# A change to a kernel

A Trainium2 kernel in Tile for eight cores. Each change is traced through the code before it is run; then its result is given, and at the end why.

## The inputs

From the reference program:

~~~python
kernel_name = 'mk_conv_seq_d4_conv_nchw512_2cd87b'
~~~

The reference program's inputs, by name, type and shape, before any split over the cores:

~~~text
x: bfloat16 [4, 512, 32, 32]
L0_conv_Wp: bfloat16 [1536, 512]
L0_conv_bp: bfloat16 [1536]
L0_conv_Wo: bfloat16 [512, 512]
L0_conv_bo: bfloat16 [512]
L1_conv_wq: bfloat16 [64, 512]
L1_conv_bq: bfloat16 [64]
L1_conv_wk: bfloat16 [64, 512]
L1_conv_bk: bfloat16 [64]
L1_conv_wv: bfloat16 [512, 512]
L1_conv_bv: bfloat16 [512]
L1_conv_gamma: bfloat16 [1]
L2_conv_norm_w: bfloat16 [512]
L2_conv_w_qkv: bfloat16 [1536, 512]
L2_conv_b_qkv: bfloat16 [1536]
L2_conv_w_proj: bfloat16 [512, 512]
L2_conv_b_proj: bfloat16 [512]
L3_conv_norm_w: bfloat16 [512]
L3_conv_norm_b: bfloat16 [512]
L3_conv_qkv_w: bfloat16 [1536, 512]
L3_conv_qkv_b: bfloat16 [1536]
L3_conv_proj_w: bfloat16 [512, 512]
L3_conv_proj_b: bfloat16 [512]
~~~

## The kernel

This version passes the check below. Parts that the changes do not touch are left out, as marked.

~~~python
import math
from concourse import bass, mybir
from concourse.masks import make_identity
from concourse.replica_groups import get_cc_xor_peer_info
F32 = mybir.dt.float32
BF = mybir.dt.bfloat16
AF = mybir.ActivationFunctionType
ALU = mybir.AluOpType
AX = mybir.AxisListType
POOL = mybir.EngineType.Pool
SP = mybir.EngineType.SP
PE = mybir.EngineType.PE
ACT = mybir.EngineType.Activation
DVE = mybir.EngineType.DVE
NARM = 512
ds = bass.ds
def input_shard_spec():
    return {}
def _bits(m):
    return bin(m).count("1")
def safe_path(tc, ins, outs):
    nc = tc.nc
    V, S, G, T = nc.vector, nc.scalar, nc.gpsimd, nc.tensor
# ... lines 24 to 30 left out
    ):
        def bank(shape, dt=F32):
            return psM.tile(shape, dt, name="smm")
        ident = cp.tile([128, 128], BF, name="sident")
        make_identity(nc, ident[:])
        ones = cp.tile([128, 128], BF, name="sones")
        V.memset(ones[:], 1.0)
        mean_c = cp.tile([128, 128], BF, name="smean")
        V.memset(mean_c[:], 1.0 / 512)
        eps = cp.tile([128, 1], F32, name="seps")
        V.memset(eps[:], 1e-5)
        gmat = cp.tile([128, 128], F32, name="sgmat")
# ... lines 43 to 47 left out
        def transposed(src, n, blocks, dst, p=128):
            pt = bank([128, blocks, n], BF)
            for b in range(blocks):
                T.transpose(pt[:, b, :], src(b), ident[0:n, 0:n])
            V.tensor_copy(dst, pt[:])
        def weight(name, rows):
            dst = cp.tile([128, 4, rows], BF, name="s" + name)
            for i in range(0, rows, 128):
                n = min(128, rows - i)
                nat = wp.tile([128, 512], BF, name="snat")
                ld(out=nat[0:n, :], in_=ins[name][i:i + n, :])
                transposed(lambda b: nat[0:n, b * 128:(b + 1) * 128], n, 4, dst[:, :, i:i + n])
            return dst
        def column(name, n, p=128):
            row = wp.tile([24, 128], BF, name="srow")
            ld(out=row[0:n, 0:p], in_=ins[name][:].rearrange("(a p) -> a p", p=p))
            pt = bank([p, n], BF)
            T.transpose(pt[:], row[0:n, 0:p], ident[0:n, 0:n])
            dst = cp.tile([p, n], F32, name="s" + name)
            V.tensor_copy(dst[:], pt[:])
            return dst
        def spread(name, lo, n, p=128):
            dst = cp.tile([p, n], BF, name="s" + name + "_s")
            ld(out=dst[:], in_=ins[name][lo:lo + n].partition_broadcast(p))
            return dst
# ... lines 73 to 83 left out
        def project(w, cols, src, half, n=128):
            ps = bank([n, 512])
            for b in range(4):
                mm(ps[:], lhsT=w[:, b, cols], rhs=src[:, b, half * 512:(half + 1) * 512], start=b == 0, stop=b == 3)
            return ps
        def tokens(src, nt, w, n):
            ps = bank([128, n])
            for b in range(4):
                mm(ps[:], lhsT=src[:, b, nt * 128:(nt + 1) * 128], rhs=w(b), start=b == 0, stop=b == 3)
            return ps
        def attend(q, k, v, n, dv, sc, dst):
            for qt in range(8):
                s = psS.tile([128, 1024], F32, name="ss")
# ... lines 97 to 100 left out
                mx = wp.tile([128, 1], F32, name="smx")
                V.tensor_reduce(mx[:], s[:], axis=AX.X, op=ALU.max)
                V.tensor_scalar_mul(mx[:], mx[:], -sc)
                p = wp.tile([128, 1024], BF, name="sp")
                den = wp.tile([128, 1], F32, name="sden")
                S.activation(p[:], s[:], AF.Exp, scale=sc, bias=mx[:], accum_out=den[:])
                V.reciprocal(den[:], den[:])
                pT = wp.tile([128, 8, 128], BF, name="spT")
# ... lines 109 to 114 left out
        def softplus(dst, src, bias, per_row, shape):
            x = wp.tile([128, 512], F32, name="sx")[0:shape[0], 0:shape[1]]
            e = wp.tile([128, 512], F32, name="se")[0:shape[0], 0:shape[1]]
            t = wp.tile([128, 512], F32, name="st")[0:shape[0], 0:shape[1]]
# ... lines 119 to 131 left out
        with tc.For_i(0, 4) as bi:
            xa = cp.tile([128, 4, 1024], BF, name="sxa")
            xb = cp.tile([128, 4, 1024], BF, name="sxb")
            xn = cp.tile([128, 4, 1024], BF, name="sxn")
            q = cp.tile([128, 4, 1024], BF, name="sq")
            k = cp.tile([128, 4, 1024], BF, name="sk")
            v = cp.tile([128, 8, 512], BF, name="sv")
            att = cp.tile([128, 8, 512], BF, name="satt")
            attT = cp.tile([128, 4, 1024], BF, name="sattT")
            ld(out=xa[:], in_=xr[:, ds(bi, 1), :, :].rearrange("p b t n -> p (b t) n"))
            def residual(w, bias, src, dst):
                for nt in range(8):
                    transposed(lambda b: att[:, nt, b * 128:(b + 1) * 128], 128, 4, attT[:, :, nt * 128:(nt + 1) * 128])
                for o in range(4):
                    for half in range(2):
                        hs = slice(half * 512, (half + 1) * 512)
                        ps = project(w, slice(o * 128, (o + 1) * 128), attT, half)
                        V.scalar_tensor_tensor(dst[:, o, hs], ps[:], bias[:, o:o + 1], src[:, o, hs], op0=ALU.add, op1=ALU.add)
# ... lines 150 to 162 left out
            kf = cp.tile([128, 8, 64], BF, name="skf")
# ... lines 164 to 171 left out
            kv = cp.tile([64, 512], BF, name="skv")
# ... lines 173 to 176 left out
            ksum = cp.tile([64, 1], F32, name="sksum")
            V.tensor_copy(ksum[:], pk[:])
            kden = cp.tile([64, 64], BF, name="skden")
            V.tensor_scalar(kden[:], ones[0:64, 0:64], ksum[:], 1e-6, op0=ALU.mult, op1=ALU.add)
            qf = cp.tile([64, 1024], BF, name="sqf")
            for half in range(2):
# ... lines 183 to 187 left out
                rd = wp.tile([64, 512], F32, name="srd")
                V.reciprocal(rd[:], pd[:])
                V.tensor_tensor(qf[:, hs], qf[:, hs], rd[:], op=ALU.mult)
            gt = cp.tile([128, 8], F32, name="sgt")
# ... lines 192 to 201 left out
            for half in range(2):
# ... lines 203 to 212 left out
                r = wp.tile([128, 512], F32, name="sr")
# ... lines 214 to 217 left out
            def qkv(w, bias, bias_r):
                for t, dst in ((0, q), (1, k)):
                    for o in range(4):
                        for half in range(2):
                            ps = project(w, slice(t * 512 + o * 128, t * 512 + (o + 1) * 128), xn, half)
                            V.tensor_scalar_add(dst[:, o, half * 512:(half + 1) * 512], ps[:], bias[:, 4 * t + o:4 * t + o + 1])
                for nt in range(8):
                    ps = tokens(xn, nt, lambda b: w[:, b, 1024:1536], 512)
                    V.tensor_tensor(v[:, nt, :], ps[:], bias_r[:], op=ALU.add)
# ... lines 227 to 229 left out
            st = cp.tile([128, 4, 2], F32, name="sst")
# ... lines 231 to 235 left out
            gs = cp.tile([128, 4, 2], F32, name="sgs")
            V.tensor_copy(gs[:], pg[:])
            ga = cp.tile([128, 2, 4], F32, name="sga")
# ... lines 239 to 253 left out
def kernel(tc, ins, outs):
    nc = tc.nc
    pid = nc.partition_id()
# ... lines 257 to 259 left out
    V, S, G, T = nc.vector, nc.scalar, nc.gpsimd, nc.tensor
    mm = T.matmul
    def after(ins, earlier):
        tc.add_manual_dep(ins.ins, earlier.ins.name, mybir.DependencyInfo(
            mybir.DependencyClass.NoSync, mybir.DependencyReason.DATA), reason="issue order")
        return ins
    def vec1(name):
        return ins[name][:]
    with tc.sbuf_pool(name="flags", bufs=1) as fp:
        flags = fp.tile([128, 8], F32, name="flags")
        V.memset(flags[:], 1.0)
        cnt = fp.tile([1, 1], mybir.dt.int32, name="cnt")
# ... lines 272 to 277 left out
        ):
            S.preload_act_table_set("natural_log_exp_and_others")
            rs_r = cp.tile([128, 2, 512], BF, name="rs_r")
            sx_r = cp.tile([128, 8], F32, name="sx_r")
            kx_r = cp.tile([128, 4, 64], BF, name="kx_r")
            sk_r = cp.tile([64, 1], F32, name="sk_r")
            AB = cp.tile([128, 8, 10, 64], BF, name="AB")
            x2_r = cp.tile([128, 4, 512], BF, name="x2_r")
            rk_r = cp.tile([128, 8], F32, name="rk_r")
            u_r = cp.tile([128, 4, 512], BF, name="u_r")
            x3_r = cp.tile([128, 4, 512], BF, name="x3_r")
            st_r = cp.tile([128, 4, 2], F32, name="st_r")
            r3_r = cp.tile([128, 4, 2, 256], BF, name="r3_r")
            fin = cp.tile([128, 4, 7, 2, 256], BF, name="fin")
            shared = [t[:] for t in (rs_r, sx_r, kx_r, sk_r, AB, x2_r, rk_r, u_r, x3_r, st_r, r3_r)]
            vb3 = cp.tile([128, 2], BF, name="vb3")
            vb3_r = cp.tile([128, 2], BF, name="vb3_r")
            shared += [fin[:], flags[:], vb3_r[:]]
            xr = ins["x"][:, :, :, :].rearrange("b (t p) h w -> p b t (h w)", p=128)
            x_own = cp.tile([128, 4, 512], BF, name="x_own")
            x_oth = cp.tile([128, 4, 512], BF, name="x_oth", tag="xo")
            wn0 = cp.tile([128, 6, 512], BF, name="wn0", tag="wn")
# ... lines 300 to 303 left out
            vq = cp.tile([2, 128], BF, name="vq")
# ... lines 305 to 308 left out
            woT = cp.tile([128, 4, 512], BF, name="woT", tag="woT")
            wqkT = cp.tile([128, 4, 128], BF, name="wqkT")
            wvT = cp.tile([128, 4, 512], BF, name="wvT", tag="wvT")
            w3T = cp.tile([128, 4, 6, 128], BF, name="w3T")
            wp3T = cp.tile([128, 4, 256], BF, name="wp3T")
# ... lines 314 to 324 left out
            with tc.collective(replica_groups=[list(range(8))], shared_outs=shared, sems=32) as cc:
                sem_i = [0]
                def next_sem():
                    sem_i[0] += 1
                    return cc.sems[sem_i[0] - 1]
                sent = next_sem()
                n_sent = [0]
                def pair_send(pairs, local=False):
                    sem = next_sem()
                    n_sent[0] += 16 * len(pairs) * local
                    for arm in tc.SwitchCoreId([POOL], n=NARM):
                        pi = get_cc_xor_peer_info(arm.logical, 1, node_id_4=arm.node_id_4)
                        for d, s in pairs:
                            cc.remote_dma(d, s, remote_sem=sem, local_sem=sent if local else None, pid=pi.peer_pid,
                                          routing_id=pi.peer_routing_id, dma_engine_mask=pi.peer_dma_mask)
                    cc.wait_inc(sem, 16 * len(pairs), acquire=[d for d, _ in pairs])
                ident = cp.tile([128, 128], BF, name="ident")
                make_identity(nc, ident[:])
                ones_c = cp.tile([128, 128], BF, name="ones_c")
                V.memset(ones_c[:], 1.0 / 512)
                ones_b = cp.tile([128, 128], BF, name="ones_b")
                V.memset(ones_b[:], 1.0)
                gmat = cp.tile([128, 128], F32, name="gmat")
# ... lines 348 to 352 left out
                warm = psP.tile([128, 512], F32, name="pp")
                for _ in range(36):
                    mm(warm[:, 0:128], lhsT=ones_b[:], rhs=ones_b[:], start=True, stop=True)
                vt = cp.tile([64, 128], BF, name="vt")
# ... lines 357 to 359 left out
                def vrow(r0, src, n):
                    ld(out=vt[r0:r0 + n, :], in_=src)
                def rows(name):
                    return vec1(name).rearrange("(a p) -> a p", p=128)
# ... lines 364 to 378 left out
                w2q = cp.tile([128, 4, 512], BF, name="w2q", tag="w2q")
                w2v = cp.tile([128, 4, 512], BF, name="w2v", tag="w2v")
                w2ks = cp.tile([128, 4, 64], BF, name="w2ks")
                wps = cp.tile([64, 512], BF, name="wps")
                wbs = cp.tile([128, 64], BF, name="wbs")
# ... lines 384 to 389 left out
                bkr = cp.tile([128, 64], BF, name="bkr")
                G.memset(bkr[:], 0.0)
                ld(out=bkr[0:1, :], in_=vec1("L1_conv_bk").rearrange("(a p) -> a p", a=1))
                bv1 = cp.tile([64, 512], BF, name="bv1")
                ld(out=bv1[:], in_=vec1("L1_conv_bv").partition_broadcast(64))
                gam = cp.tile([128, 1], BF, name="gam")
                ld(out=gam[:], in_=vec1("L1_conv_gamma").partition_broadcast(128))
                def bank(shape, dt=F32, pool=psM):
                    return pool.tile(shape, dt, name="mm" if pool is psM else "pp")
                def keep(n, last):
                    pw = bank([128, 512], F32, psP)
                    for _ in range(n):
                        last = after(mm(pw[:], lhsT=ones_b[:], rhs=woT[:, 0, :], start=True, stop=True), last)
                def transpose4(src_blocks, pool=psM):
                    pt = bank([128, 4, 128], BF, pool)
                    for i, s in enumerate(src_blocks):
                        T.transpose(pt[:, i, :], s, ident[:])
                    return pt
                wT0 = cp.tile([128, 4, 3, 4, 64], BF, name="wT0", tag="wT")
                qT = [cp.tile([128, 2, 512], BF, name=f"qT{j}", tag=f"q{j}") for j in range(2)]
                kT = [cp.tile([128, 2, 512], BF, name=f"kT{j}", tag=f"k{j}") for j in range(2)]
                v_sb = cp.tile([128, 8, 4, 65], BF, name="v_sb", tag="v")
                V.memset(v_sb[:, :, :, 64:65], 1.0)
                onef = cp.tile([128, 1], F32, name="onef")
                V.memset(onef[:], 1.0)
                vec = cp.tile([128, 64], F32, name="vec")
                vecb = cp.tile([128, 64], BF, name="vecb")
                vqc = cp.tile([128, 2], F32, name="vqc")
                xh = [x_own, x_oth]
                def wt0_tile(i):
                    pt = transpose4([wn0[:, i, b * 128:(b + 1) * 128] for b in range(4)], psP if i > 2 else psM)
                    for s in range(2):
                        h, t = divmod(2 * i + s, 3)
                        V.tensor_copy(wT0[:, :, t, h, :], pt[:, :, s * 64:(s + 1) * 64])
                def l0_qk(j, t, half):
                    ps = bank([128, 512])
                    for b in range(4):
                        mm(ps[:], lhsT=wT0[:, b, t, 2 * j:2 * j + 2, :], rhs=xh[half][:, b, :], start=b == 0, stop=b == 3)
                    if t == 0:
                        V.tensor_scalar_add(qT[j][:, half, :], ps[:], vqc[:, j:j + 1])
                    else:
                        V.tensor_copy(kT[j][:, half, :], ps[:])
                def l0_v(nt):
                    ps = bank([128, 256])
                    half, o = divmod(nt, 4)
                    for b in range(4):
                        mm(ps[:], lhsT=xh[half][:, b, o * 128:(o + 1) * 128], rhs=wT0[:, b, 2, :, :], start=b == 0, stop=b == 3)
                    V.tensor_copy(v_sb[:, nt, :, 0:64], ps[:].rearrange("p (h d) -> p h d", h=4))
# ... lines 438 to 442 left out
                den0 = cp.tile([128, 8, 4], F32, name="den0")
                rs_s = cp.tile([128, 2, 512], BF, name="rs_s", tag="rs")
                rs_o = cp.tile([128, 2, 512], BF, name="rs_o", tag="ro")
                def l0_scores(j, half):
                    pT = wp.tile([128, 8, 2, 512], BF, name="pT", bufs=3)
                    for kt in range(8):
                        s = psS.tile([128, 2, 512], F32, name="s")
                        kh, ko = divmod(kt, 4)
                        for h in range(2):
                            hs = slice(h * 64, (h + 1) * 64)
                            mm(s[:, h, :], lhsT=kT[j][hs, kh, ko * 128:(ko + 1) * 128], rhs=qT[j][hs, half, :], start=True, stop=True)
                        S.activation(pT[:, kt, :, :], s[:], AF.Exp, scale=0.125)
                    return pT
                def l0_av(j, half, pT):
                    rq = wp.tile([128, 4, 128], BF, name="rq")
# ... lines 458 to 490 left out
                ab = cp.tile([128, 10, 64], BF, name="ab")
                G.memset(ab[:, 8:10, :], 0.0)
                wpsT = cp.tile([128, 4, 64], BF, name="wpsT")
# ... lines 494 to 520 left out
                A = cp.tile([128, 4, 8, 64], BF, name="A", tag="w2v")
                kor = cp.tile([1, 2, 8, 64], BF, name="kor")
# ... lines 523 to 529 left out
                am = cp.tile([128, 4], F32, name="am")
# ... lines 531 to 538 left out
                bo = cp.tile([128, 4], F32, name="bo")
                V.tensor_tensor(bo[:], pbo[:, 0:4], vec[:, V_BO:V_BO + 4], op=ALU.add)
                qb3 = cp.tile([128, 2], F32, name="qb3")
# ... lines 542 to 553 left out
                kb = cp.tile([128, 4], BF, name="kb")
                ob = cp.tile([128, 4], F32, name="ob")
# ... lines 556 to 559 left out
                km = cp.tile([128, 1], F32, name="km")
# ... lines 561 to 563 left out
                x1 = cp.tile([128, 4, 512], BF, name="x1", tag="x1")
                sx = cp.tile([128, 8], F32, name="sx")
                xT = cp.tile([128, 4, 512], BF, name="xT", tag="sq")
                chunks = [(0, rs_o[:, 0, :]), (2, rs_r[:, 0, :]), (3, rs_r[:, 1, :]), (1, rs_o[:, 1, :])]
                px = [None] * 4
                for ct in (0, 2):
                    px[ct] = psS.tile([128, 2, 512], F32, name="s")[:, 0, :]
# ... lines 571 to 577 left out
                kf = cp.tile([128, 4, 64], BF, name="kf")
                qfb = cp.tile([64, 512], BF, name="qfb")
                spk = cp.tile([128, 512], F32, name="spk", tag="rb")[:, 0:256]
                kfx = cp.tile([128, 4, 64], BF, name="kfx")
                sk = cp.tile([64, 1], F32, name="sk")
                skf = cp.tile([64, 1], F32, name="skf")
                skb = cp.tile([64, 64], BF, name="skb")
                kv = cp.tile([64, 512], BF, name="kv")
                qn = cp.tile([64, 512], BF, name="qn")
                gt = cp.tile([128, 12], F32, name="gt")
                gg = cp.tile([128, 4], F32, name="gg")
                pb = cp.tile([128, 2], F32, name="pb")
                eps2 = cp.tile([128, 1], F32, name="eps2")
                G.memset(eps2[:], 1e-5)
                x2 = cp.tile([128, 6, 512], BF, name="x2", tag="wn")[:, 0:4, :]
                sc2 = 512.0 ** -0.5
                with tc.manual_schedule(engines={PE, ACT, DVE}):
                    def warm_up(n):
                        pw = bank([128, 512], F32, psP)
                        for _ in range(n):
                            mm(pw[:], lhsT=ones_b[:], rhs=woT[:, 0, :], start=True, stop=True)
# ... lines 599 to 607 left out
                    mx1 = wp.tile([128, 4, 256], BF, name="mx1", bufs=1)
                    pskf = bank([128, 256])[:]
                    mm(pskf.rearrange("p (a b) -> p a b", a=4), lhsT=ones_b[:], rhs=bkr[:].unsqueeze(1).to_broadcast([128, 4, 64]), start=True, stop=False)
                    psq = psS.tile([128, 2, 512], F32, name="s")[0:64, 0, :]
                    ptx = psS.tile([128, 2, 4, 256], BF, name="s")
# ... lines 613 to 631 left out
                    qe = wp.tile([128, 512], F32, name="tt")[0:64]
# ... lines 633 to 669 left out
                    rn = cp.tile([128, 512], F32, name="rn", tag="rb")[0:64]
# ... lines 671 to 679 left out
                    pv2 = [psS.tile([128, 2, 512], F32, name="s")[:, 0, :] if ct % 2 else bank([128, 512])[:] for ct in range(4)]
# ... lines 681 to 683 left out
                    for ct in (0, 2, 1, 3):
                        if ct % 2:
                            t_ = wp.tile([128, 512], BF, name="tt")
# ... lines 687 to 691 left out
                    sq = cp.tile([128, 4, 512], BF, name="sq", tag="sq")
                    psm, psb = bank([128, 512]), bank([128, 512])
                    u_o = cp.tile([128, 4, 512], BF, name="u_o", tag="w2q")
                    ups = [psS.tile([128, 2, 512], F32, name="s") for _ in range(2)]
                    def l2_u(b):
                        for nt in range(4):
                            mm(ups[nt // 2][:, nt % 2, :], lhsT=x2[:, b, nt * 128:(nt + 1) * 128], rhs=AB[:, :, 4 + b, :], start=b == 0, stop=b == 3)
                    def l2_mean(b):
                        mm(psm[:], lhsT=ones_c[:], rhs=x2[:, b, :], start=b == 0, stop=b == 3)
# ... lines 701 to 715 left out
                    rb = cp.tile([128, 512], F32, name="rb", tag="rb")
# ... lines 717 to 725 left out
                    rbx = wp.tile([1, 2, 512], BF, name="rbx", tag="mx1", bufs=1)
# ... lines 727 to 729 left out
                    rt = cp.tile([128, 4], F32, name="rt")
                    rk = cp.tile([128, 8], F32, name="rk")
                    def l2_rt():
                        for nt in range(4):
                            for n, t_ in enumerate((rbh, rbl)):
                                mm(pst[:, nt:nt + 1], lhsT=t_[:, nt * 128:(nt + 1) * 128], rhs=ones_b[0:1, 0:1], start=n == 0, stop=n == 1)
                        V.tensor_copy(rt[:], pst[:, 0:4])
                        V.tensor_scalar_mul(rk[:, 0:4], rt[:], sc2)
                        V.tensor_tensor(rk[:, 4:8], pst[:, 4:8], rk[:, 0:4], op=ALU.mult)
                        pair_send([(rk_r[:], rk[:])], True)
                    g = cp.tile([128, 4, 512], BF, name="g", tag="x1")
# ... lines 741 to 750 left out
                p2 = wp.tile([128, 8, 2, 512], BF, name="pT", bufs=3)[:, :, 0, :]
                pa = cp.tile([128, 4, 512], BF, name="pa", tag="sq")
                for kt in range(8):
                    kx_, rk_, o = (x2, rk, kt) if kt < 4 else (x2_r, rk_r, kt - 4)
                    s = psS.tile([128, 2, 512], F32, name="s")
# ... lines 756 to 765 left out
                den2 = wp.tile([1, 512], F32, name="den2", tag="mx1", bufs=1)
# ... lines 767 to 769 left out
                rden = cp.tile([128, 512], F32, name="rden", tag="rb")
# ... lines 771 to 773 left out
                gb = cp.tile([128, 1], F32, name="gb")
                gs = cp.tile([128, 4], F32, name="gs")
                sts = cp.tile([128, 4, 2], F32, name="sts")
                gv = cp.tile([128, 4], F32, name="gv")
                x3 = cp.tile([128, 4, 512], BF, name="x3", tag="xo")
                st = cp.tile([128, 4, 2], F32, name="st")
                xn = [cp.tile([128, 2, 512], BF, name=f"xn{b}", tag=f"xn{b}") for b in range(4)]
                sqj = cp.tile([128, 2, 512], BF, name="sqj", tag="rs")[:, 0]
                def l2_mm(o, kts):
                    for kt in kts:
                        ut, k = (u_o, kt) if kt < 4 else (u_r, kt - 4)
                        mm(l2_ps[o][:], lhsT=ut[:, k, o * 128:(o + 1) * 128], rhs=p2[:, kt, :], start=kt == 0, stop=kt == 7)
                def l2_tt(o):
                    tt[o] = wp.tile([128, 512], F32, name="tt")
                    V.tensor_tensor(tt[o][:], l2_ps[o][:], rden[:], op=ALU.mult)
                def l2_x3(o):
                    V.scalar_tensor_tensor(x3[:, o, :], tt[o][:], ob[:, o:o + 1], x2[:, o, :], op0=ALU.add, op1=ALU.add,
                                           accum_out=st[:, o, 0:1])
                    if o == 3:
                        pair_send([(x3_r[:, o, :], x3[:, o, :])], True)
                    S.activation(sqj, x3[:, o, :], AF.Square, accum_out=st[:, o, 1:2])
                    pair_send([(st_r[:, o, :], st[:, o, :])] + [(x3_r[:, o, :], x3[:, o, :])] * (o < 3), True)
                def gn_sums(b):
                    G.tensor_tensor(sts[:, b, :], st[:, b, :], st_r[:, b, :], op=ALU.add)
                    mm(psg[:, b, :], lhsT=gmat[:], rhs=sts[:, b, :], start=True, stop=True)
                def gn_var(b):
                    V.tensor_scalar(gv[:, b:b + 1], psg[:, b, 0:1], psg[:, b, 0:1], psg[:, b, 1:2], op0=ALU.mult, op1=ALU.subtract)
                    V.tensor_scalar_mul(gs[:, b:b + 1], psg[:, b, 0:1], -1.0)
                def gn_rstd(b):
                    S.activation(gv[:, b:b + 1], gv[:, b:b + 1], AF.Ln, scale=-1.0, bias=eps2[:])
                    S.activation(gv[:, b:b + 1], gv[:, b:b + 1], AF.Exp, scale=-0.5)
                def xn_dve(b, own):
                    src_, g_ = (x3, par) if own else (x3_r, oth)
                    V.tensor_scalar(xn[b][:, ds(g_, 1), :], src_[:, b, :].unsqueeze(1), gs[:, b:b + 1], gv[:, b:b + 1], op0=ALU.add, op1=ALU.mult)
                def xn_act(b):
                    S.activation(xn[b][:, ds(par, 1), :], x3[:, b, :].unsqueeze(1), AF.Identity, scale=gv[:, b:b + 1], bias=gb[:])
                q3 = [cp.tile([128, 2, 512], BF, name=f"q3{h}", tag=f"q{h}") for h in range(2)]
                k3 = [cp.tile([128, 2, 512], BF, name=f"k3{h}", tag=f"k{h}") for h in range(2)]
                v3 = cp.tile([128, 8, 2, 129], BF, name="v3", tag="v")
                V.memset(v3[:, :, :, 128:129], 1.0)
                def l3_qk(tiles, bs):
                    for b in bs:
                        for ps, cols in tiles:
                            for k, (h, t, half) in enumerate(cols):
                                mm(ps[:, k, :], lhsT=w3T[:, b, 2 * t + h, :], rhs=xn[b][:, half, :], start=b == 0, stop=b == 3)
                def l3_q_out(ps, half):
                    V.tensor_scalar_add(q3[0][:, half, :], ps[0][:], qb3[:, 0:1])
                    S.activation(q3[1][:, half, :], ps[1][:], AF.Identity, bias=qb3[:, 1:2])
                v_ins = []
                def l3_v(nt):
                    half, o = divmod(nt, 4)
                    ps = bank([128, 2, 128])
                    for b in range(4):
                        mm(ps[:], lhsT=xn[b][:, half, o * 128:(o + 1) * 128], rhs=w3T[:, b, 4:6, :], start=b == 0, stop=b == 3)
                    v_ins.append(V.tensor_copy(v3[:, nt, :, 0:128], ps[:]))
                den3 = cp.tile([128, 8, 2], F32, name="den3")
                r3_o = cp.tile([128, 4, 2, 256], BF, name="r3_o", tag="woT")
                fo = cp.tile([128, 4, 2, 256], BF, name="fo", tag="wvT")
                sc3 = 1.0 / math.sqrt(128.0)
                out = outs[0][:, :, :, :].rearrange("b (t p) h w -> p b t (h w)", p=128)
                def l3_scores(c, kks, pT):
                    half, o = divmod(c, 2)
                    qs = slice(o * 256, (o + 1) * 256)
                    for kk in kks:
                        s = psS.tile([128, 2, 2, 256], F32, name="s")
                        for u in range(2):
                            kh, ko = divmod(2 * kk + u, 4)
                            for h in range(2):
                                mm(s[:, u, h, :], lhsT=k3[h][:, kh, ko * 128:(ko + 1) * 128], rhs=q3[h][:, half, qs], start=True, stop=True)
                        S.activation(pT[:, 2 * kk:2 * kk + 2, :, qs], s[:], AF.Exp, scale=sc3)
                def av_scaled(av, k):
                    rq = wp.tile([128, 2, 128], BF, name="rq3")
                    rec = den3[:, k, :]
                    V.reciprocal(rec, av[:, :, 128])
                    V.tensor_tensor(rq[:], av[:, :, 0:128], rec.unsqueeze(2).to_broadcast([128, 2, 128]), op=ALU.mult)
                    return rq
                def av_mm(c, h):
                    av = bank([128, 2, 129])
                    for q in range(2):
                        qs = slice((c % 2 * 2 + q) * 128, (c % 2 * 2 + q + 1) * 128)
                        for kt in range(8):
                            mm(av[:, q, :], lhsT=pT3[c // 2][:, kt, h, qs], rhs=v3[:, kt, h, :], start=kt == 0, stop=kt == 7)
                    return av_scaled(av, c * 2 + h)
                def last_mm(q, middle=None):
                    av = bank([128, 2, 129])
                    for h in range(2):
                        for kt in range(8):
                            if middle and (h, kt) == (1, 4):
                                middle()
                            mm(av[:, h, :], lhsT=pT3[1][:, kt, h, 256 + q * 128:384 + q * 128], rhs=v3[:, kt, h, :], start=kt == 0, stop=kt == 7)
                    return av_scaled(av, 6 + q)
                def last_tr(q, rq):
                    pt = bank([128, 2, 128], BF, psP)
                    for h in range(2):
                        T.transpose(pt[:, h, :], rq[:, h, :], ident[:])
                    copy = S.copy(r3_o[:, 3, q], pt[:].rearrange("p h n -> p (h n)"))
                    pair_send([(r3_r[:, 3, q], r3_o[:, 3, q])], True)
                    return copy
                def av_tr(c, h, rq):
                    pt = bank([128, 2, 128], BF, psP)
                    for q in range(2):
                        T.transpose(pt[:, q, :], rq[:, q, :], ident[:])
                    V.tensor_copy(r3_o[:, c, h, :], pt[:].rearrange("p a b -> p (a b)"))
                    if h:
                        pair_send([(r3_r[:, c], r3_o[:, c])], True)
                groups = [((1, 2, 3), (4, 5, 6, 7))] * 2 + [((2, 3), (1, 4, 5), (6, 7)), ((2, 3), (4, 5), (1, 6, 7))]
                fsem = [None] * 4
                def out_send(c, cols=slice(0, 256)):
                    if fsem[c] is None:
                        fsem[c] = [next_sem() for _ in groups[c]]
                    for arm in tc.SwitchCoreId([POOL], n=NARM):
                        r = arm.logical % 8
                        if r:
                            pi = get_cc_xor_peer_info(arm.logical, r, node_id_4=arm.node_id_4)
                            k = [r in g_ for g_ in groups[c]].index(True)
                            for o in [slice(0, 2)] if cols == slice(0, 256) else range(2):
                                cc.remote_dma(fin[:, c, r - 1, o, cols], fo[:, c, o, cols], remote_sem=fsem[c][k], local_sem=sent, pid=pi.peer_pid,
                                              routing_id=pi.peer_routing_id, dma_engine_mask=pi.peer_dma_mask)
                def out_store(c, sends=1):
                    for arm in tc.SwitchCoreId([POOL, SP], n=NARM):
                        if arm.logical % 8 == 0:
                            cols = slice(c * 256, (c + 1) * 256)
                            nc.sync.dma_start(out=out[:, 0, 0:2, cols], in_=fo[:, c])
                            for k, rs in enumerate(groups[c]):
                                inc = sum(_bits(get_cc_xor_peer_info(arm.logical + r, r, node_id_4=arm.node_id_4).peer_dma_mask) for r in rs)
                                cc.wait_inc(fsem[c][k], inc * sends, acquire=[fin[:, c, r - 1] for r in rs])
                                for b in sorted({r // 2 for r in rs}):
                                    lo = max(2 * b, 1)
                                    nc.sync.dma_start(out=out[:, b, (2 if b == 0 else 0):4, cols],
                                                      in_=fin[:, c, lo - 1:2 * b + 1].rearrange("p r o n -> p (r o) n"))
                def res(c, cols):
                    lo = c % 2 * 256
                    return xres[:, :, c // 2, lo + cols.start:lo + cols.stop]
                def proj(ps, c, cols, ws, start=True):
                    for o in range(2):
                        for w in ws:
                            src = (r3_o if w < 2 else r3_r)[:, c]
                            if c == 3:
                                src = src.rearrange("p a b -> p (a b)")[:, cols.start * 2 + w % 2 * 128:cols.start * 2 + w % 2 * 128 + 128]
                            else:
                                src = src[:, w % 2, cols]
                            mm(ps[:, o, :], lhsT=wp3T[:, w, o * 128:(o + 1) * 128], rhs=src, start=start and w == 0, stop=w == 3 and (start or o == 1))
                def proj_own(ps, c, cols):
                    mm(ps, lhsT=ident[:], rhs=res(c, cols), start=True, stop=False)
                    proj(ps, c, cols, range(2), False)
                def proj_peer(ps, c, cols):
                    proj(ps, c, cols, range(2, 4), False)
                    S.copy(fo[:, c, :, cols], ps)
                    out_send(c, cols)
                halves = [slice(0, 128), slice(128, 256)]
                full = slice(0, 256)
                def l3_out(c):
                    ps = bank([128, 2, 256])
                    proj(ps, c, full, range(4))
                    V.tensor_tensor(fo[:, c], ps[:], res(c, full), op=ALU.add)
                    out_send(c, full)
                psg = bank([128, 4, 2], F32, psP)
                l2_ps = [None] * 4
                with tc.manual_schedule(engines={PE, ACT, DVE}):
                    def l3_kq(b):
                        if b < 3:
                            l3_qk(kps, (b,))
                        for h in range(2):
                            mm(qps[h][:], lhsT=w3T[:, b, h, :], rhs=xn[b][:, 0, :], start=b == 0, stop=b == 3)
                        if b == 3:
                            l3_qk(kps, (b,))
                    for o in range(2):
                        l2_ps[o] = bank([128, 512])
                        l2_mm(o, range(8))
                        l2_tt(o)
                        l2_x3(o)
                    l2_ps[2] = bank([128, 512])
                    l2_mm(2, range(8))
                    gn_sums(0)
                    l2_tt(2)
                    gn_var(0)
                    gn_rstd(0)
                    l2_x3(2)
                    l2_ps[3] = bank([128, 512])
                    l2_mm(3, range(4))
                    gn_sums(1)
                    l2_mm(3, range(4, 8))
                    xn_dve(0, True)
                    gn_var(1)
                    xn_dve(0, False)
                    gn_rstd(1)
                    G.tensor_tensor(gb[:], gs[:, 1:2], gv[:, 1:2], op=ALU.mult)
                    xn_act(1)
                    l2_tt(3)
                    l2_x3(3)
                    xn_dve(1, False)
                    kps = [(psS.tile([128, 2, 512], F32, name="s"), [(h, 1, g_) for g_ in range(2)]) for h in range(2)]
                    qps = [bank([128, 512]) for _ in range(2)]
                    l3_kq(0)
                    gn_sums(2)
                    gn_var(2)
                    gn_rstd(2)
                    xn_dve(2, True)
                    xn_dve(2, False)
                    l3_kq(1)
                    gn_sums(3)
                    gn_var(3)
                    gn_rstd(3)
                    xn_dve(3, True)
                    xn_dve(3, False)
                    l3_kq(2)
                    l3_kq(3)
                    l3_q_out(qps, 0)
                    for g_ in range(2):
                        V.tensor_copy(k3[0][:, g_, :], kps[0][0][:, g_, :])
                        S.copy(k3[1][:, g_, :], kps[1][0][:, g_, :])
                pT3 = [wp.tile([128, 8, 2, 512], BF, name="pT", bufs=3) for _ in range(2)]
                xres = cp.tile([128, 2, 2, 512], BF, name="xres", tag="x1")
                V.memset(xres[:, 0, :, 0:1], 0.0)
                for src, g_ in ((x3, par), (x3_r, oth)):
                    ld(out=xres[:, :, ds(g_, 1), :], in_=src[:, ds(par * 2, 2), :].unsqueeze(2))
                with tc.manual_schedule(engines={PE, ACT, DVE}):
                    for nt in range(3):
                        l3_v(nt)
                    l3_scores(0, (0, 1), pT3[0])
                    for o in range(2):
                        V.tensor_scalar_add(xres[:, o], xres[:, o], pb[:, o:o + 1])
                    rng = cp.tile([128, 8], F32, name="rng")
                    def ranges():
                        V.memset(rng[:], 1.0)
                        for k, (t_, p_, ax) in enumerate(((den0, 128, AX.XY), (den2, 1, AX.X))):
                            for c0, op in ((0, ALU.min), (5, ALU.max)):
                                yield V.tensor_reduce(rng[0:p_, c0 + k:c0 + k + 1], t_[:], axis=ax, op=op)
                        yield V.tensor_reduce(rng[0:64, 3:4], qfb[:], axis=AX.X, op=ALU.min)
                        yield V.tensor_reduce(rng[:, 4:5], kf[:], axis=AX.XY, op=ALU.min)
                    ranges = ranges()
                    for nt, c, kk in ((3, 0, 2), (4, 0, 3), (5, 1, 0), (6, 1, 1), (7, 1, 2)):
                        l3_v(nt)
                        l3_scores(c, (kk,), pT3[0])
                        next(ranges)
                    next(ranges)
                    a = av_mm(0, 0)
                    l3_scores(1, (3,), pT3[0])
                    b_ = av_mm(0, 1)
                    qps = [bank([128, 512]) for _ in range(2)]
                    for h in range(2):
                        for b in range(4):
                            mm(qps[h][:], lhsT=w3T[:, b, h, :], rhs=xn[b][:, 1, :], start=b == 0, stop=b == 3)
                        av_tr(0, h, (a, b_)[h])
                    l3_q_out(qps, 1)
                    a = av_mm(1, 0)
                    b_ = av_mm(1, 1)
                    av_tr(1, 0, a)
                    l3_scores(2, (0, 1), pT3[1])
                    av_tr(1, 1, b_)
                    l3_out(0)
                    l3_scores(2, (2, 3), pT3[1])
                    l3_out(1)
                    l3_scores(3, (0,), pT3[1])
                    a = av_mm(2, 0)
                    l3_scores(3, (1,), pT3[1])
                    b_ = av_mm(2, 1)
                    l3_scores(3, (2,), pT3[1])
                    pt = bank([128, 4, 128], BF, psP)
                    for h, rq in enumerate((a, b_)):
                        for q in range(2):
                            T.transpose(pt[:, 2 * h + q, :], rq[:, q, :], ident[:])
                    V.tensor_copy(r3_o[:, 2, :, :].rearrange("p a b -> p (a b)"), pt[:].rearrange("p a b -> p (a b)"))
                    pair_send([(r3_r[:, 2], r3_o[:, 2])], True)
                    l3_scores(3, (3,), pT3[1])
                    ps2 = bank([128, 2, 256])
                    proj_own(ps2[:], 2, full)
                    a = last_mm(0)
                    proj_peer(ps2[:], 2, full)
                    b_ = last_mm(1, lambda: last_tr(0, a))
                    ps3 = [psS.tile([128, 2, 512], F32, name="s")[:, 0, 0:256].rearrange("p (a b) -> p a b", a=2) for _ in range(2)]
                    V.tensor_reduce(rng[:, 2:3], den3[:], axis=AX.XY, op=ALU.min)
                    V.tensor_reduce(rng[:, 7:8], den3[:], axis=AX.XY, op=ALU.max)
                    V.tensor_scalar(rng[:, 0:3], rng[:, 0:3], 1e-18, None, op0=ALU.is_ge)
                    V.tensor_scalar(rng[:, 3:5], rng[:, 3:5], 4e-5, None, op0=ALU.is_ge)
                    V.tensor_scalar(rng[:, 5:8], rng[:, 5:8], 1e18, None, op0=ALU.is_le)
                    V.tensor_reduce(flags[:, 7:8], rng[:], axis=AX.X, op=ALU.min)
                    gsem = next_sem()
                    for arm in tc.SwitchCoreId([POOL], n=NARM):
                        r = arm.logical % 8
                        if r:
                            pi = get_cc_xor_peer_info(arm.logical, r, node_id_4=arm.node_id_4)
                            cc.remote_dma(flags[:, r - 1:r], flags[:, 7:8], remote_sem=gsem, local_sem=sent, pid=pi.peer_pid,
                                          routing_id=pi.peer_routing_id, dma_engine_mask=pi.peer_dma_mask)
                    proj_own(ps3[0], 3, halves[0])
                    last_copy = last_tr(1, b_)
                    proj_peer(ps3[0], 3, halves[0])
                    proj_own(ps3[1], 3, halves[1])
                    proj_peer(ps3[1], 3, halves[1])
                for arm in tc.SwitchCoreId([POOL], n=NARM):
                    if arm.logical % 8 == 0:
                        inc = sum(_bits(get_cc_xor_peer_info(arm.logical + r, r, node_id_4=arm.node_id_4).peer_dma_mask) for r in range(1, 8))
                        cc.wait_inc(gsem, inc, acquire=[flags[:, 0:7]])
                out_store(0)
                out_store(1)
                out_store(2)
                out_store(3, 4)
                for arm in tc.SwitchCoreId([POOL], n=NARM):
                    r = arm.logical % 8
                    to_0 = _bits(get_cc_xor_peer_info(arm.logical, r, node_id_4=arm.node_id_4).peer_dma_mask) if r else 0
                    cc.wait_inc(sent, n_sent[0] + 8 * to_0, acquire_for_writing=[r3_o[:], fo[:], flags[:, 7:8]], block_collective=True)
                fmin = cp.tile([128, 1], F32, name="fmin")
                V.tensor_reduce(fmin[:], flags[:], axis=AX.X, op=ALU.min)
                pc = bank([1, 1])
                mm(pc[:], lhsT=fmin[:], rhs=onef[:], start=True, stop=True)
                V.tensor_copy(cnt[:], pc[:])
        n = nc.values_load(cnt[0:1, 0:1], min_val=0, max_val=128, skip_runtime_bounds_check_because="a count of 128 rows")
        with tc.If(n < 128):
            safe_path(tc, ins, outs)
~~~

## The check

Each version is built for the chip and then run in the instruction-level simulator with its race detector on. The run must end, and the outputs must be finite and agree with the reference within bounds. A version can fail by a data race, a semaphore race, a deadlock, NaN or inf, wrong values, a read of memory that it has not written, or a refusal by the build. The simulator fills memory that was never written with NaN and refuses most reads of bytes that still belong to an earlier tile. Tile gives a tile its slot at its first write; tiles of one tag take their slots in the order in which the code first writes them, while other ready work may be reordered; a deadlock over slots is found when the kernel is built. The race detector takes semaphore waits and drains, with what follows from them, as order. Queue order serves between TensorE's matmuls and transposes, except in the row-tile case below; on another engine it does not order a compute instruction's write after an earlier compute instruction's read, whatever the distance. It also counts as data races, when nothing orders them, two engines on one PSUM bank and 32-partition quadrant, reads included; two matmuls from different row tiles of one tiling mode into one bank and quadrant; and two Pool instructions in which different Q7 cores both read or both write the same 16 partitions, the cores being counted from each operand's start partition. A wait on an engine's compute instruction covers its earlier compute instructions. Most reads of SBUF or PSUM bytes last written under another tensor's name are refused, padding included.

## Change 1, to the kernel above

~~~diff
--- before.py
+++ after.py
@@ -1002,26 +1002,34 @@
                         yield V.tensor_reduce(rng[0:64, 3:4], qfb[:], axis=AX.X, op=ALU.min)
                         yield V.tensor_reduce(rng[:, 4:5], kf[:], axis=AX.XY, op=ALU.min)
                     ranges = ranges()
-                    for nt, c, kk in ((3, 0, 2), (4, 0, 3), (5, 1, 0), (6, 1, 1), (7, 1, 2)):
+                    for nt, kk in ((3, 2), (5, 3)):
                         l3_v(nt)
-                        l3_scores(c, (kk,), pT3[0])
                         next(ranges)
+                        l3_v(nt + 1)
+                        next(ranges)
+                        l3_scores(0, (kk,), pT3[0])
+                    l3_v(7)
                     next(ranges)
+                    l3_scores(1, (0,), pT3[0])
                     a = av_mm(0, 0)
-                    l3_scores(1, (3,), pT3[0])
+                    l3_scores(1, (1,), pT3[0])
                     b_ = av_mm(0, 1)
                     qps = [bank([128, 512]) for _ in range(2)]
                     for h in range(2):
                         for b in range(4):
                             mm(qps[h][:], lhsT=w3T[:, b, h, :], rhs=xn[b][:, 1, :], start=b == 0, stop=b == 3)
                         av_tr(0, h, (a, b_)[h])
+                        l3_scores(1, (2 + h,), pT3[0])
                     l3_q_out(qps, 1)
+                    next(ranges)
+                    l3_out(0)
                     a = av_mm(1, 0)
                     b_ = av_mm(1, 1)
                     av_tr(1, 0, a)
                     l3_scores(2, (0, 1), pT3[1])
                     av_tr(1, 1, b_)
-                    l3_out(0)
+                    l3_scores(2, (2, 3), pT3[1])
+                    l3_out(1)
                     l3_scores(2, (2, 3), pT3[1])
                     l3_out(1)
                     l3_scores(3, (0,), pT3[1])
~~~

### Trace

1. The diff, hunk by hunk.
 - The V loop becomes `for nt, kk in ((3, 2), (5, 3))`: `l3_v(nt)`, `next(ranges)`, `l3_v(nt + 1)`, `next(ranges)`, `l3_scores(0, (kk,), pT3[0])`. It touches `v3`, `rng`, `pT3[0]` and PSUM tags "mm" and "s".
 - `l3_v(7)`, `next(ranges)` and `l3_scores(1, (0,), ...)` follow the loop.
 - `l3_scores(1, (1,), ...)` replaces kk 3 between the two `av_mm(0, ...)` calls.
 - `l3_scores(1, (2 + h,), ...)` enters the `qps` loop.
 - `next(ranges)` and `l3_out(0)` are placed after `l3_q_out(qps, 1)`; the old `l3_out(0)` is removed.
 - After `av_tr(1, 1, b_)`, the added lines are `l3_scores(2, (2, 3), pT3[1])` and `l3_out(1)`. The unchanged context below still holds the same two lines. This touches `pT3[1]`, `fo[:, 1]`, `fin[:, 1]`, `fsem[1]` and `sent`.

2. V coverage. `nt` 0, 1, 2 are done earlier. The first trip does 3 and 4, the second does 5 and 6, and then 7 follows. All eight `v3[:, nt]` are written once before `av_mm(0, 0)` reads `kt` 0 to 7. Closed.

3. Score coverage for `pT3[0]`. For c = 0, kk 0 and 1 are written earlier, 2 in the first trip and 3 in the second. `av_mm(0, h)` reads columns 0 to 255 of all eight `kt`, all written. For c = 1, kk 0, 1, 2 and 3 are written before `av_mm(1, 0)`, which reads columns 256 to 511. The new c = 1 writes interleave with c = 0 reads, but at different columns. `l3_scores(1, ...)` reads `q3[h][:, 0]`, written by `l3_q_out(qps, 0)`. The second half, needed by c = 2, is written by `l3_q_out(qps, 1)` before the first c = 2 call. Closed by those indices.

4. The generator. Each trip of the outer loop has two `op` values, giving 4 yields, plus two more, so 6 in all. The new calls are 2 × 2 = 4 in the loop, one after `l3_v(7)` and one after `l3_q_out`, so 6. No StopIteration, and every column 0, 1, 3 to 6 is written; columns 2 and 7 come from `den3` later. Closed.

5. PSUM slots. Could the moved calls stop the build over slots? At `l3_out(0)` the two `qps` banks have had their readers in `l3_q_out` written already, and `a`, `b_` are SBUF tiles "rq3" whose readers `av_tr(0, h)` come first. The new "s" tiles inside the `qps` loop each have their `S.activation` reader in the same call. Nothing waits on a later reader. Closed.

6. `l3_out(0)` placed earlier. `proj(ps, 0, full, range(4))` reads `r3_o[:, 0]` (both halves from `av_tr(0, 0)` and `av_tr(0, 1)`) and `r3_r[:, 0]`, which the `pair_send` in `av_tr(0, 1)` acquires. That send is issued before `l3_out(0)`, on both peers alike, and depends on nothing after it, so no cycle between the pair. The addend `res(0, full)` reads `xres` after the `pb` additions. Closed.

7. The doubled `l3_scores(2, (2, 3), pT3[1])`. It recomputes the same values from unchanged `q3`, `k3`. The writes of `pT3[1][:, 4:8, :, 0:256]` come from ACT twice, with ordinary Tile tracking between them, and before `av_mm(2, 0)`. Only wasted time. Closed.

8. The doubled `l3_out(1)`. Its body is
 `V.tensor_tensor(fo[:, c], ps[:], res(c, full), op=ALU.add)` then `out_send(c, full)`.
 Could the second call be harmless because the values repeat? On a core with r = 1, first call: DVE writes `fo[:, 1]`, and Pool issues one `cc.remote_dma(fin[:, 1, 0, 0:2, cols], fo[:, 1, 0:2, cols], remote_sem=fsem[1][0], local_sem=sent, ...)`. On the second call `fsem[1]` is no longer None, so the same semaphores are used: DVE rewrites `fo[:, 1]`, and a second transfer goes to the same `fin[:, 1, 0]`.

9. Source side of step 8. The first transfer reads `fo[:, 1]` until its completion reaches `sent`. The only printed wait on `sent` is at the end, `cc.wait_inc(sent, ..., acquire_for_writing=[r3_o[:], fo[:], flags[:, 7:8]], ...)`. That line grants writing on `fo`, and it stands after the second `l3_out(1)`. Between the two calls, two score rounds and one projection run, which is time but no wait. Whether Tile's own tracking covers a `remote_dma` source is not printed, but the explicit `acquire_for_writing` argues that it does not. In the original code `fo[:, c]` is written once per column range, so no such rewrite existed; c = 3 uses columns 0 to 127 and 128 to 255.

10. Destination side. Two transfers from core 1 write the same bytes of `fin[:, 1, 0]` on core 0. The Trainium skill's DMA page says that descriptors through one engine start in order but an earlier write need not have finished, and that only the completion semaphore gives an order. No wait on `sent` or `fsem[1]` lies between the two issues. So these two remote writes are unordered, even if step 9's tracking were kinder. On core 0, `r` is 0, so it sends nothing, but it is the receiver.

11. The receiver's wait. For one sender with mask bits m, `out_store(1)` uses `sends=1`, so group k waits for the sum of m over its ranks, while the arrivals now total twice that. With groups `((1, 2, 3), (4, 5, 6, 7))`, group 0 and equal m: the wait needs 3m and 6m arrive. Two sends from rank 1 and one from rank 2 satisfy it with rank 3 still missing. After it, `nc.sync.dma_start(... in_=fin[:, c, lo - 1:2 * b + 1] ...)` reads bytes that a second transfer may still write. That is both a wait different increments can meet and an unordered read against a write. For c = 3, by contrast, `sends` is 4 for 2 column halves × 2 `o`, which shows the count must follow the sends.

12. The closing count. Sends per non-zero core were c = 0, 1, 2 at one each, c = 3 at four, flags at one: 8, matching `8 * to_0`. Now there are 9. The final wait can pass with one transfer still reading `fo` or `flags`. It does not hang, since more arrives than is awaited.

13. Weighing. Values are the same in both copies, so wrong numbers are unlikely to appear first, and no wait lacks increments. The earliest event in time is the second DVE write of `fo[:, 1]` beside the first transfer's read, followed by the second remote write on `fin[:, 1]`; nothing orders either pair. The semaphore faults on `fsem[1]` and `sent` come at later waits, so a semaphore report is the main rival. A builder check on writing a source not yet acquired is possible but unprinted. The forecast is a data race around `fo[:, 1]` and `fin[:, 1]`, from the repeated `l3_out(1)`.

Verdict before the run: it fails with a data race (chance of passing: 4 in 100).

### Result

The version failed with a data race.

~~~text
concourse.bass_interp.WorkerRaceCondition: Worker process crashed during simulation: 2 (exit code 1), 7 (exit code 1), 8 (exit code 1)
Worker 2 raised bass_rust.RaceCondition: Single-core race (core 1)
WRITE(fo_5995) without proper synchronization with prior op READ(fo_5995) that updates collective_0_88 to 304, but this WRITE only waited on collective_0_88 >= 0. The prior op reads the source of core 1's remote-DMA group 22: 0 of 1 directions arrived. The prior op is SDMA packets on hostgen queue block 1 (after this core's REBASE #1) engines 0,1,2,3,4,5,6,7,8,9,10,11,12,13,14,15 (#22 on engine 0).
Prior Instruction I-11973 :  PL RemoteDMAHostgenTriggerAnt wait:S[monotonic_255]>=R[Pool_monotonic_255_cnt] out=[dt.bfloat16@fin_134_set+3584:[[14336, 128], [1, 512]]] in=[dt.bfloat16@fo_5995_set+512:[[2048, 128], [1, 512]]] local_sem_update=SyncUpdate(sync_type='semaphore', id=101, ant_name='collective_0_88', update_mode='sem-add-imm', update_value=16, update_reg=None) dma_engine_masks=[65535] alu_ops=[0] n_srcs=[1] n_dsts=[1] dst_core_ids=[4] dst_routing_ids=[0] dst_write_sems=[120] dst_write_sem_names=['collective_19_88'] src_core_ids=[256] src_read_sems=[256] src_read_sem_names=['']  layer [cut]
Current Instruction I-12438 : DVE TensorTensor wait:S[PE_88]>=1011 out=[dt.bfloat16@fo_5995_set+512:[[2048, 128], [1, 512]]] in=[dt.float32@mm_12429_set:[[512, 128], [1, 512]], dt.bfloat16@xres_10227_set+256:[[2048, 128], [1024, 2], [1, 256]]] op=AluOpType.add  update:S[DVE_88]++1 layer=timed_kernel
Prior Instruction Traceback:
File "kernel.py", line 1032, in kernel
l3_out(1)
File "kernel.py", line 929, in l3_out
out_send(c, full)
File "kernel.py", line 890, in out_send
cc.remote_dma(fin[:, c, r - 1, o, cols], fo[:, c, o, cols], remote_sem=fsem[c][k], local_sem=sent, pid=pi.peer_pid,
~~~

## Trying a fix

Steps 8 and 9 found it: instruction I-12438 is the second `l3_out(1)` writing `fo_5995_set+512`, that is `fo[:, 1]`, while transfer I-11973 from the first call reads it; `collective_0_88` at 304, which is `sent`, was never awaited. One call must go.

~~~diff
--- before.py
+++ after.py
@@ -1031,6 +1031,4 @@
                     l3_scores(2, (2, 3), pT3[1])
                     l3_out(1)
-                    l3_scores(2, (2, 3), pT3[1])
-                    l3_out(1)
                     l3_scores(3, (0,), pT3[1])
                     a = av_mm(2, 0)
~~~

With one pair left, `fo[:, 1]` is written once and each `fin[:, 1, r - 1]` receives one transfer. The awaited counts match again: one send for `out_store(1)` and `8 * to_0` on `sent`. The interleaved V, score and `l3_out(0)` order stays. The remaining risk is a fault of that order which the race hid, such as a slot of `bank` or the early send of `fo[:, 0]`; steps 2 to 6 hold, so it is small. Chance of passing: 94 in 100.

The patched version passed the check.

The passing run confirms that one `l3_out(1)` clears the check; the patched version was not run on a chip. The patch cures the fault. It gives up only the duplicate score rounds and send, and keeps the new V, score and `l3_out(0)` order. The cause's "was never awaited" is too wide: the closing `cc.wait_inc(sent, ...)` does await `sent`, but after the second write. No other printed chunk is sent twice.

## Why change 1 failed

The deciding rule, settled from the tools' source: `cc.wait_inc` declares a count, and by default this core's later accesses to the buffers it lists (later writes, for `acquire_for_writing=`) wait for it. It never reaches back to an earlier write. Before the change, each part of `fo` was written once ahead of its send, so these lines needed no such wait.

On a chip (not run) the reported pair rewrites equal values, so it likely changes no byte. The doubled send is worse: `fsem[1]` receives more than `sends=1` announces, so core 0 may store a peer's part of `fin` before it lands. Whether that timing occurs is unclear.

The trace in hindsight. The forecast was right, and its cause is the reported one. Steps 8 and 9 decided it. The recounts in steps 4 and 12 hold: six yields for 4 + 1 + 1 calls; sends 3 + 4 + 1 = 8, with the duplicate 9.

Step 9 left open whether Tile's own tracking covers a `remote_dma` source; the message settles that for this pair, since the write waited for no count of the send. Step 11 assumed equal masks across ranks. The extra count on `fsem[1]` and `sent` (steps 11 and 12) and the double write of `fin` (step 10) are in no printed message (those of workers 7 and 8 are not printed), and the patched version has none of them.

To carry over, when a diff moves a call that fills a buffer and sends it to a peer, count its calls in the resulting text, context lines included: a second call with the same columns rewrites the source, so for a send with `local_sem=` the rewrite must be ordered after the first send's read, as by a wait that lists the source and stands after the first send and before that rewrite, and the announced semaphore counts must grow with the sends.
